# A change to a kernel

A Trainium2 kernel in raw Bass. Each change is traced through the code before it is run; then its result is given, and at the end why.

## The inputs

From the reference program:

~~~python
kernel_name = 'mk_flamingo_gated_d1_seqx_r4_baa6c3'
~~~

The reference program's inputs, by name, type and shape:

~~~text
x: float32 [64, 128, 256]
ctx_1024: float32 [64, 128, 256]
mask_BxS2_bf0: bool [64, 128]
g_xattn: float32 [1]
g_ffn: float32 [1]
L0_xattn_Wq: float32 [256, 1024]
L0_xattn_Wk: float32 [256, 1024]
L0_xattn_Wv: float32 [256, 1024]
L0_xattn_Wo: float32 [1024, 256]
L0_xattn_bo: float32 [256]
L0_ffn_w_gate: float32 [768, 256]
L0_ffn_w_up: float32 [768, 256]
L0_ffn_w_down: float32 [256, 768]
~~~

## The kernel

This version passes the check below. Parts that the changes do not touch are left out, as marked.

~~~python
from contextlib import ExitStack
import concourse.bass as bass
from concourse import mybir
ALU = mybir.AluOpType
ACT = mybir.ActivationFunctionType
F32 = mybir.dt.float32
F32R = mybir.dt.float32r
I16 = mybir.dt.int16
U16 = mybir.dt.uint16
U8 = mybir.dt.uint8
X = mybir.AxisListType.X
ABSMAX = bass.bass_isa.ReduceOp.absmax
P = 128
NB = 4
HD = 64
SCALE = HD ** -0.5
# ... lines 17 to 22 left out
def split(hi, lo):
    return [(hi, hi), (lo, hi), (hi, lo)]
def wait(eng, s, n):
    if not isinstance(n, int) or n > 0:
        eng.wait_ge(s, n)
def attention(nc, x, ctx, mask, g_xattn, wq, wk, wv, wo, bo, w_ffn, ident, x1_d, xn2_d, w_raw, amax_x):
    B, S, D = x.shape
# ... lines 30 to 35 left out
    T = NB * P
    VH = 512
    assert NC == 8 and INNER == 2 * VH
    YC = 3
    jobs = []
    for c in range(NC):
        jobs += [(c, "q", 0)]
        if c == NC - 1:
            jobs += [(c, "t", n) for n in range(KC)]
        jobs += [(c, "k", 0)]
        if c < 2:
            jobs += [(c, "v", 2 * c), (c, "v", 2 * c + 1)]
        elif c < 6:
            jobs += [(c, "v", NB + c - 2)]
        if c == YC:
            jobs += [(c, "y", 0), (c, "y", 1)]
    jobs += [(NC - 1, "t", n) for n in range(KC, 2 * KC)]
    NJ = len(jobs)
    FIRST = 2 * KC
    y_at = jobs.index((YC, "y", 0))
    last_k = jobs.index((NC - 1, "k", 0))
    assert NJ % 2 == 0 and FIRST % 2 == 0 and y_at % 2 == 0
    def first_job(n):
        return NJ - FIRST + n
    def jobs_of(c, kind):
        return [(i, n) for i, (cc, k, n) in enumerate(jobs) if cc == c and k == kind]
    def nth(g, i):
        if isinstance(g, int) and g == G:
            return i % 2, NJ // 2 * G - 1
        skipped = 0 if isinstance(g, int) and (g < 0 or (g == 0 and i < y_at)) else 1
        if isinstance(g, int) and g == G - 1 and i == last_k:
            skipped += KC // 2
        return i % 2, (FIRST + i) // 2 + (NJ // 2) * g - skipped
    with ExitStack() as st:
        def sb(name, shape, dt=F32):
            return st.enter_context(nc.sbuf_tensor(name, shape, dt))
        def sem(name):
            return st.enter_context(nc.semaphore(name))
        w_hi = [sb(f"w{n}_hi", [P, KC * INNER], F32R) for n in "qkvo"]
        w_lo = [sb(f"w{n}_lo", [P, KC * INNER], F32R) for n in "qkvo"]
        x_in = sb("x_in", [P, NB, D])
        ctx_in = sb("ctx_in", [P, NB, D])
        xn = sb("xn", [P, NB, D])
# ... lines 79 to 86 stand in the diff
        probT = sb("probT", [P, 2, NB, P])
        neg_max = sb("neg_max", [P, 2, NB])
        psums = sb("psums", [P, 2, NB])
        rsums = sb("rsums", [P, 2, NB])
        o_hi = sb("o_hi", [P, T], F32R)
        o_lo = sb("o_lo", [P, T], F32R)
        yT_sb = sb("yT_sb", [P, KC, T])
        mask_u8 = sb("mask_u8", [P, NB, P], U8)
        mask_add = sb("mask_add", [P, NB, P])
        causal = sb("causal", [P, P])
        x1 = sb("x1", [P, NB, D])
        xn2 = sb("xn2", [P, NB, D])
        bo_g = sb("bo_g", [P, D])
        tg = sb("tg", [P, 1])
        stats = sb("stats", [P, NB, 6])
        mean = sb("mean", [P, NB])
        stats2 = sb("stats2", [P, NB, 6])
        mean2 = sb("mean2", [P, NB])
        vare = sb("vare", [P, NB])
        vare2 = sb("vare2", [P, NB])
        m_sum, m_dif, v_sum, m_sq, v_eps = (sb(n, [P, NB]) for n in ("m_sum", "m_dif", "v_sum", "m_sq", "v_eps"))
        rstd = sb("rstd", [P, NB])
        rstd2 = sb("rstd2", [P, NB])
        mhalf = sb("mhalf", [P, NB])
        proj = [st.enter_context(nc.psum_tensor(f"proj{b}", [P, T], F32)) for b in range(2)]
        score = [st.enter_context(nc.psum_tensor(f"score{h}", [P, NB, P], F32)) for h in range(2)]
        trans = st.enter_context(nc.psum_tensor("trans", [P, NB, P], F32))
        pv = st.enter_context(nc.psum_tensor("pv", [P, NB, P], F32))
        yT = [st.enter_context(nc.psum_tensor(f"yT{n}", [P, T], F32)) for n in range(KC)]
        w_loaded = [sem(f"w{n}_loaded") for n in "qkvo"]
        w_high = sem("w_high")
        w_ready = sem("w_ready")
        small_loaded = sem("small_loaded")
        x_loaded = sem("x_loaded")
        ctx_loaded = sem("ctx_loaded")
        mask_loaded = sem("mask_loaded")
        ident_zero = sem("ident_zero")
        consts = sem("consts")
        gate_ready = sem("gate_ready")
        bo_ready = sem("bo_ready")
        stats_done = sem("stats_done")
        var_ready = sem("var_ready")
        rstd_ready = sem("rstd_ready")
        xn_ready = sem("xn_ready")
        xres_ready = sem("xres_ready")
        mask_ready = sem("mask_ready")
# ... lines 133 to 138 stand in the diff
        exp_done = sem("exp_done")
        recip_done = sem("recip_done")
        normed = sem("normed")
        transposed = sem("transposed")
        probT_copied = [sem(f"probT_copied{h}") for h in range(2)]
        pv_done = sem("pv_done")
        out_high = sem("out_high")
        out_split = sem("out_split")
        yT_copied = sem("yT_copied")
        wo_done = sem("wo_done")
        stats2_done = sem("stats2_done")
        var2_ready = sem("var2_ready")
        rstd2_ready = sem("rstd2_ready")
        xn2_ready = sem("xn2_ready")
        x1_stored = sem("x1_stored")
        xn2_stored = sem("xn2_stored")
        W1 = w_raw.shape[1] // 3
        NBLK = W1 // WBLOCK
        w_int = sb("w_int", [P, W1], I16)
        w_max = sb("w_max", [P, NBLK])
        w_scale = sb("w_scale", [P, NBLK])
        w_inv = sb("w_inv", [P, NBLK])
        ffn_loaded = sem("ffn_loaded")
        dequantised = sem("dequantised")
        def wait_x1(eng, g):
            if isinstance(g, int) and g == 0:
                return
            for i, n in jobs_of(YC, "y"):
                b, before = nth(g, i)
                eng.wait_ge(copied[b], before + 1)
        def drive(eng, step):
            for c in range(NC):
                step(0, c)
            with eng.Fori(1, G - 1) as i:
                for c in range(NC):
                    step(i, c)
            for c in range(NC):
# ... lines 176 to 187 left out
        def _(sp):
# ... lines 189 to 192 left out
            def load_mask(g):
                rows = mask[bass.ds(g * NB, NB)].rearrange("(o b) k -> o b k", o=1)
                sp.dma_start(mask_u8[:], rows.broadcast_to([P, NB, P])).then_inc(mask_loaded, 16)
# ... lines 196 to 214 left out
            def load_next(g):
                sp.wait_ge(mask_ready, g + 1)
                sp.wait_ge(projected[1], nth(g, 1)[1])
# ... lines 218 to 224 left out
            for n, w in enumerate(w_ffn):
# ... lines 226 to 235 left out
        def _(gp):
# ... lines 237 to 251 left out
            def step(g, c):
                u, new, soft, old, more = parts(g, c)
                if soft:
                    for h in range(2):
                        gp.wait_ge(recip_done, 2 * (u - 1) + h + 1)
                        pr = prob[:, (c + 1) % 2, h]
                        gp.tensor_tensor(pr, pr, rsums[:, h, :].rearrange("p (b o) -> p b o", o=1).broadcast_to([P, NB, P]),
                                         ALU.mult).then_inc(normed, 1)
                if c == YC and new:
                    gp.wait_ge(x_loaded, 16 * (g + 1))
                    wait_x1(gp, g)
                    gp.tensor_tensor(xres[:], x_in[:], bo_g[:].rearrange("p (o n) -> p o n", o=1).broadcast_to([P, NB, D]),
                                     ALU.add).then_inc(xres_ready, 1)
                if c == YC + 1 and new and not (isinstance(g, int) and g == 0):
                    make_rstd2(g - 1)
                if c == 5 and new and more:
                    make_rstd(g + 1)
            make_rstd(0)
            gp.wait_ge(gate_ready, 1)
            gp.tensor_scalar(bo_g[:], bo_g[:], tg[:, 0:1], None, ALU.mult).then_inc(bo_ready, 1)
            gp.wait_ge(bo_ready, 1)
            drive(gp, step)
            make_rstd2(G - 1)
        @block.scalar
        def _(act):
            def w_high_part(n):
                act.wait_ge(w_loaded[n], 16)
                nc.scalar.activation(w_hi[n][:], w_stage(n), ACT.Copy).then_inc(w_high, 1)
            def high(g, i, n):
                b, before = nth(g, i)
                act.wait_ge(projected[b], before + 1)
                nc.scalar.activation(t_hi[n // KC][:, n % KC, :], proj[b][:], ACT.Copy).then_inc(high_done, 1)
            def exps(u, c, h):
                wait(act, transposed, 2 * (u - 2) + h + 1)
                act.wait_ge(max_done, 2 * u + h + 1)
                wait(act, normed, 2 * (u - 1) + h + 1)
                for b in range(NB):
                    nc.scalar.activation(prob[:, c % 2, h, b, :], masked[:, h, b, :], ACT.Exp,
                                         bias=neg_max[:, h, b:b + 1],
                                         accum_out=psums[:, h, b:b + 1]).then_inc(exp_done, 1)
            def step(g, c):
                u, new, soft, old, more = parts(g, c)
                if new:
                    (i, _), = jobs_of(c, "q")
# ... lines 296 to 302 stand in the diff
                    for i, n in ts[:KC]:
                        high(g, i, n)
                if old:
                    act.wait_ge(transposed, 2 * (u - 2) + 1)
                    wait(act, pv_done, u - 2)
                    nc.scalar.activation(probT[:, 0], trans[:], ACT.Copy).then_inc(probT_copied[0], 1)
                if c == 2 and not (isinstance(g, int) and g == 0):
                    copy_y(g - 1)
                if soft:
                    exps(u - 1, c + 1, 0)
                if new:
                    (i, _), = jobs_of(c, "k")
# ... lines 315 to 321 stand in the diff
                    exps(u - 1, c + 1, 1)
                if nxt:
                    high(g, *ts[KC + 1])
                if old:
                    act.wait_ge(pv_done, u - 1)
                    wait(act, wo_done, u - 2)
                    nc.scalar.activation(o_hi[:], pv[:], ACT.Copy).then_inc(out_high, 1)
            def copy_y(g):
                act.wait_ge(wo_done, NC * (g + 1))
                wait_x1(act, g)
                for k in range(KC):
                    nc.scalar.activation(yT_sb[:, k, :], yT[k][:], ACT.Copy).then_inc(yT_copied, 1)
            w_high_part(0)
            w_high_part(1)
            for n in range(2 * KC):
                high(-1, first_job(n), n)
            w_high_part(2)
            act.wait_ge(small_loaded, 32)
            nc.scalar.activation(tg[:], tg[:], ACT.Tanh).then_inc(gate_ready, 1)
            w_high_part(3)
            drive(act, step)
        @block.vector
        def _(dve):
            def w_low_part(n):
                dve.wait_ge(w_high, n + 1)
                nc.vector.tensor_tensor(w_lo[n][:], w_stage(n), w_hi[n][:].bitcast(F32), ALU.subtract).then_inc(w_ready, 1)
            MOMENTS = NB + 6
            def moments(stats, mean, var_eps, done, n, ready):
                v = nc.vector
                dve.wait_ge(done, n)
                v.tensor_tensor(m_sum[:], stats[:, :, 1], stats[:, :, 4], ALU.add).then_inc(done, 1)
                v.tensor_tensor(m_dif[:], stats[:, :, 1], stats[:, :, 4], ALU.subtract).then_inc(done, 1)
                v.tensor_tensor(v_sum[:], stats[:, :, 2], stats[:, :, 5], ALU.add).then_inc(done, 1)
                dve.wait_ge(done, n + 3)
                v.tensor_scalar(mean[:], m_sum[:], 0.5, None, ALU.mult).then_inc(done, 1)
                v.tensor_tensor(m_sq[:], m_dif[:], m_dif[:], ALU.mult).then_inc(done, 1)
                v.tensor_scalar(v_eps[:], v_sum[:], 1.0 / D, EPS, ALU.mult, ALU.add).then_inc(done, 1)
                dve.wait_ge(done, n + 6)
                v.scalar_tensor_tensor(var_eps[:], m_sq[:], 0.25, v_eps[:], ALU.mult, ALU.add).then_inc(ready, 1)
            def layernorm_stats(g):
                dve.wait_ge(x_loaded, 16 * (g + 1))
                for b in range(NB):
                    nc.vector.bn_stats(stats[:, b, :], x_in[:, b, :]).then_inc(stats_done, 1)
            def layernorm_moments(g):
                moments(stats, mean, vare, stats_done, MOMENTS * g + NB, var_ready)
            def normalise(g):
                dve.wait_ge(rstd_ready, g + 1)
                for b in range(NB):
                    last = nc.vector.tensor_scalar(xn[:, b, :], x_in[:, b, :], mean[:, b:b + 1], rstd[:, b:b + 1],
                                                   ALU.subtract, ALU.mult)
                last.then_inc(xn_ready, 1)
            def low(g, i, n, high_before):
                b, before = nth(g, i)
# ... lines 375 to 383 stand in the diff
                        dve.wait_ge(scored, n)
                        wait(dve, exp_done, NB * (n - 2))
# ... lines 386 to 391 stand in the diff
                    dve.wait_ge(mask_loaded, 16 * (g + 1))
                    if isinstance(g, int) and g == 0:
                        dve.wait_ge(consts, 2)
                    nc.vector.scalar_tensor_tensor(mask_add[:], mask_u8[:], -FMAX,
                                                   causal[:].rearrange("p (o k) -> p o k", o=1).broadcast_to([P, NB, P]),
                                                   ALU.mult, ALU.min).then_inc(mask_ready, 1)
                    dve.wait_ge(mask_ready, g + 1)
                if old:
                    dve.wait_ge(transposed, 2 * (u - 2) + 2)
# ... lines 401 to 406 stand in the diff
                        cols = slice((n // NB) * VH, (n // NB + 1) * VH)
                        nc.vector.tensor_copy(v_sb[:, n % NB, cols], proj[b][:]).then_inc(copied[b], 1)
                if nxt:
                    low(g, *jobs_of(c, "t")[KC], 2 * KC * (g + 1) + KC)
                if c == 6 and new and more:
                    layernorm_moments(g + 1)
# ... lines 413 to 424 stand in the diff
                    dve.wait_ge(out_high, u - 1)
                    wait(dve, wo_done, u - 2)
                    nc.vector.tensor_tensor(o_lo[:], pv[:].rearrange("p b q -> p (b q)"), o_hi[:].bitcast(F32), ALU.subtract).then_inc(out_split, 1)
                if isinstance(g, int):
                    for work, n in beside.get((g, c), []):
                        work(n)
                if ys:
                    residual(g, 1)
                if c == YC + 1 and new and not (isinstance(g, int) and g == 0):
                    second_stats(g - 1)
                if c == 5 and new and more:
                    layernorm_stats(g + 1)
                if c == 6 and new and more:
                    normalise(g + 1)
                if c == YC + 3 and new and not (isinstance(g, int) and g == 0):
                    second_norm(g - 1)
                if c == NC - 1 and new and not (isinstance(g, int) and g == 0):
                    second_max(g - 1)
            def wide(a):
                return a[:].rearrange("p (a o) -> p a o", o=1).broadcast_to([P, NBLK, WBLOCK])
            def blocks(n):
                return w_raw[:, n * W1:(n + 1) * W1].rearrange("p (a b) -> p a b", b=WBLOCK)
            ints = w_int[:].rearrange("p (a b) -> p a b", b=WBLOCK)
            def weight_scales(n):
                dve.wait_ge(ffn_loaded, 48)
                wait(dve, dequantised, 5 * n)
                nc.vector.tensor_reduce(w_max[:], blocks(n), X, ALU.max, apply_absolute_value=True).then_inc(dequantised, 1)
                dve.wait_ge(dequantised, 5 * n + 1)
                nc.vector.tensor_scalar(w_scale[:], w_max[:], 1.0 / WQMAX, TINY, ALU.mult, ALU.max).then_inc(dequantised, 1)
                dve.wait_ge(dequantised, 5 * n + 2)
                nc.vector.reciprocal(w_inv[:], w_scale[:]).then_inc(dequantised, 1)
            def weight_ints(n):
                dve.wait_ge(dequantised, 5 * n + 3)
                nc.vector.tensor_tensor(ints, blocks(n), wide(w_inv), ALU.mult).then_inc(dequantised, 1)
            def weight_values(n):
                dve.wait_ge(dequantised, 5 * n + 4)
                nc.vector.tensor_tensor(blocks(n), ints, wide(w_scale), ALU.mult).then_inc(dequantised, 1)
# ... lines 462 to 464 left out
            def residual(g, n):
                dve.wait_ge(xres_ready, g)
                wait(dve, x1_stored, 16 * (g - 1))
                i, _ = jobs_of(YC, "y")[n]
                b, before = nth(g, i)
                dve.wait_ge(projected[b], before + 1)
                rows = slice(n * NB // 2, (n + 1) * NB // 2)
                nc.vector.scalar_tensor_tensor(x1[:, rows], proj[b][:].rearrange("p (b d) -> p b d", d=D), tg[:, 0:1],
                                               xres[:, rows], ALU.mult, ALU.add).then_inc(copied[b], 1)
# ... lines 474 to 478 left out
            def second_norm(g):
                dve.wait_ge(rstd2_ready, g + 1)
                wait(dve, xn2_stored, 16 * g)
                for b in range(NB):
                    nc.vector.tensor_scalar(xn2[:, b, :], x1[:, b, :], mean2[:, b:b + 1], rstd2[:, b:b + 1],
                                            ALU.subtract, ALU.mult).then_inc(xn2_ready, 1)
# ... lines 485 to 504 left out
        def _(pe):
            pe.wait_ge(consts, 1)
            def product(b, before, stat, mov, n=KC):
                wait(pe, copied[b], before)
                passes = [(k, s, m) for k in range(n) for s, m in split(0, 1)]
                for j, (k, s, m) in enumerate(passes):
                    last = nc.tensor.matmul(proj[b][:], stat(s, k), mov(m, k), start=(j == 0), stop=(j == len(passes) - 1))
                last.then_inc(projected[b], 1)
            def weights_left(g, c, i, n):
                b, before = nth(g, i)
                w, t = (w_hi[n], w_lo[n]), (t_hi[n], t_lo[n])
                product(b, before, lambda s, k: w[s][:, k * INNER + c * P:k * INNER + (c + 1) * P], lambda m, k: t[m][:, k, :])
            def value(g, i, n):
                b, before = nth(g, i)
                e, half = n % NB, n // NB
                t, w = (t_hi[1], t_lo[1]), (w_hi[2], w_lo[2])
                product(b, before, lambda s, k: t[s][:, k, e * P:(e + 1) * P],
                        lambda m, k: w[m][:, k * INNER + half * VH:k * INNER + (half + 1) * VH])
            def transpose_in(g, i, n):
                b, before = nth(g, i)
                if n == 0:
                    pe.wait_ge(xn_ready, g + 2)
                if n == KC:
                    pe.wait_ge(ctx_loaded, 16 * (g + 2))
                wait(pe, copied[b], before)
                src = (xn, ctx_in)[n // KC]
                for e in range(NB):
                    last = nc.tensor.transpose(proj[b][:, e * P:(e + 1) * P], src[:, e, (n % KC) * P:(n % KC + 1) * P], ident[:])
                last.then_inc(projected[b], 1)
            def transpose_prob(u, c, h):
                pe.wait_ge(normed, 2 * u + h + 1)
                wait(pe, probT_copied[1 - h], u + h)
                for b in range(NB):
                    last = nc.tensor.transpose(trans[:, b, :], prob[:, c % 2, h, b, :], ident[:])
                last.then_inc(transposed, 1)
            def times_v(u, c):
                for h in range(2):
                    pe.wait_ge(probT_copied[h], u + 1)
                wait(pe, out_split, u)
                for b in range(NB):
                    for h in range(2):
                        last = nc.tensor.matmul(pv[h * HD:(h + 1) * HD, b, :], v_sb[:, b, c * P + h * HD:c * P + (h + 1) * HD],
                                                probT[:, h, b, :], start=True, stop=True)
                last.then_inc(pv_done, 1)
            def scores(g, c, u):
                for kind in "qk":
                    (i, _), = jobs_of(c, kind)
                    b, before = nth(g, i)
                    pe.wait_ge(copied[b], before + 1)
# ... lines 554 to 565 stand in the diff
                for k in range(KC):
                    for j, (s, m) in enumerate(split(0, 1)):
                        at = c * D + k * P
                        last = nc.tensor.matmul(yT[k][:], w[s][:, at:at + P], o[m][:], start=(c == 0 and j == 0),
                                                stop=(c == NC - 1 and j == 2), skip_group_check=True)
                last.then_inc(wo_done, 1)
            def transpose_y(g, i, n):
                b, before = nth(g, i)
                pe.wait_ge(yT_copied, KC * g)
                wait(pe, copied[b], before)
                for e in range(2):
                    for k in range(KC):
                        last = nc.tensor.transpose(proj[b][:, (e * KC + k) * P:(e * KC + k + 1) * P],
                                                   yT_sb[:, k, (2 * n + e) * P:(2 * n + e + 1) * P], ident[:])
                last.then_inc(projected[b], 1)
            def step(g, c):
                u, new, soft, old, more = parts(g, c)
                co = (c - 2) % NC
                nxt = c == NC - 1 and new and more
                ts = jobs_of(c, "t")
                first = isinstance(g, int) and g == 0 and c == 0
                oldest = not isinstance(g, int) or 3 <= u < U + 3
                if first:
                    pe.wait_ge(w_ready, 1)
                if new:
                    weights_left(g, c, jobs_of(c, "q")[0][0], 0)
                if nxt:
                    transpose_in(g, *ts[0])
                if oldest and c != NC - 2:
                    if isinstance(g, int) and u == 3:
                        pe.wait_ge(w_ready, 4)
                    if c == 3:
                        wait(pe, yT_copied, KC * g)
                    out_product(u - 3, (c - 3) % NC)
                if nxt:
                    transpose_in(g, *ts[1])
                if old:
# ... lines 603 to 605 left out
                if new:
                    weights_left(g, c, jobs_of(c, "k")[0][0], 1)
# ... lines 608 to 615 left out
                if new:
                    for i, n in jobs_of(c, "v"):
                        value(g, i, n)
                ys = jobs_of(c, "y") if new and not (isinstance(g, int) and g == 0) else []
# ... lines 620 to 627 left out
                if new:
# ... lines 629 to 632 left out
            for i, n in jobs_of(YC, "y"):
# ... lines 634 to 650 left out
def product(nc, bank, stat, mov, KC):
    passes = [(k, s, m) for k in range(KC) for s, m in split(0, 1)]
    for j, (k, s, m) in enumerate(passes):
        last = nc.tensor.matmul(bank, stat(s, k), mov(m, k), start=(j == 0), stop=(j == len(passes) - 1))
    return last
def gate_products(nc, w_raw, ident, xn2_d, n_x_d, gate_d, wup, wd, n_x, xT, stage, amax_x, ext_gate, s_x, G):
    I, KC = wup[0].shape[2], wup[0].shape[1]
    D = KC * P
    IC, T = I // P, NB * P
    RING = IC
    W1 = IC * D
    with ExitStack() as st:
        def sb(name, shape, dt=F32):
            return st.enter_context(nc.sbuf_tensor(name, shape, dt))
        def sem(name):
            return st.enter_context(nc.semaphore(name))
# ... lines 667 to 671 left out
        ring = [st.enter_context(nc.psum_tensor(f"ring{n}", [P, T], F32)) for n in range(RING)]
        tr = [st.enter_context(nc.psum_tensor(f"tr{k}", [P, T], F32)) for k in range(KC)]
# ... lines 674 to 699 left out
        def _(sp):
# ... lines 701 to 724 left out
        def _(gp):
# ... lines 726 to 728 left out
        def _(act):
            for n in range(len(w_jobs)):
                act.wait_ge(w_transposed, n + 1)
                to, bank = weights(n, 0)
                nc.scalar.activation(to, bank, ACT.Copy).then_inc(w_high, 1)
            def quantise_x(t, b):
                wait(act, n_x_stored[b], 8 * (t - b))
                wait(act, x_ready, KC * (t - 1))
                for k in range(KC):
                    act.wait_ge(x_transposed, KC * t + k + 1)
                    nc.scalar.activation(n_x[:, b, k, :], tr[k][:], ACT.Copy, scale=inv_x[:, 0:1]).then_inc(x_int, 1)
                wait(act, product_done, IC * (t - 1))
                for k in range(KC):
                    act.wait_ge(x_int, KC * t + k + 1)
                    nc.scalar.activation(xT[b][0][:, k, :], n_x[:, b, k, :], ACT.Copy).then_inc(x_high, 1)
            def step(t, b, last):
                if not last:
                    quantise_x(t + 1, 1 - b)
                for n in range(IC):
# ... lines 748 to 751 left out
                    nc.scalar.activation(stage[b][:, n * T:(n + 1) * T], ring[n][:], ACT.Copy).then_inc(staged, 1)
# ... lines 753 to 756 left out
        def _(dve):
# ... lines 758 to 760 left out
            v.tensor_scalar(s_x[:], a2[:], 1.0 / QMAX, TINY, ALU.mult, ALU.max).then_inc(scale_step, 1)
            dve.wait_ge(scale_step, 1)
            v.reciprocal(inv_x[:], s_x[:]).then_inc(scale_step, 1)
            dve.wait_ge(scale_step, 2)
            for n in range(len(w_jobs)):
                dve.wait_ge(w_high, n + 1)
                to, bank = weights(n, 1)
                v.tensor_tensor(to, bank, weights(n, 0)[0].bitcast(F32), ALU.subtract).then_inc(w_copied, 1)
            def low(t, b):
                wait(dve, product_done, IC * (t - 1))
                for k in range(KC):
                    dve.wait_ge(x_high, KC * t + k + 1)
                    v.tensor_tensor(xT[b][1][:, k, :], n_x[:, b, k, :], xT[b][0][:, k, :].bitcast(F32), ALU.subtract).then_inc(x_ready, 1)
            def extremes(t, b, h):
                dve.wait_ge(staged, IC * t + (h + 1) * HI)
                for e, op in enumerate((ALU.max, ALU.min)):
                    v.tensor_reduce(ext_gate[:, e, bass.ds(2 * t + h, 1)], stage[b][:, h * HI * T:(h + 1) * HI * T],
# ... lines 778 to 786 left out
        def _(pe):
            for n, (kind, m, k, h) in enumerate(w_jobs):
# ... lines 789 to 816 left out
def gate_scales(nc, gate_d, last_gate, ext_gate, s_x, s_g, k_g, k_p, s_p, G, N):
    with ExitStack() as st:
        def sb(name, shape, dt=F32):
            return st.enter_context(nc.sbuf_tensor(name, shape, dt))
        def sem(name):
            return st.enter_context(nc.semaphore(name))
# ... lines 823 to 839 left out
        with ExitStack() as st1:
            block = st1.enter_context(nc.Block())
            @block.gpsimd
            def _(gp):
# ... lines 844 to 846 left out
            def _(act):
                act.wait_ge(step_done, 7)
                nc.scalar.activation(sig_top[:], n_top[:], ACT.Sigmoid, scale=s_g[:, 0:1]).then_inc(top_sig, 1)
            @block.vector
            def _(dve):
# ... lines 852 to 861 left out
                chain(v.tensor_scalar(a4[:], a3[:], s_x[:, 0:1], 1.0 / QMAX, ALU.mult, ALU.mult))
                chain(v.tensor_scalar(s_g[:], a4[:], TINY, None, ALU.max))
                chain(v.reciprocal(inv_g[:], s_g[:]))
                chain(v.tensor_scalar(k_g[:], inv_g[:], s_x[:, 0:1], None, ALU.mult))
                chain(v.tensor_scalar(unit_p[:], s_g[:], 1.0 / 65536.0, None, ALU.mult))
                chain(v.tensor_scalar(n_top[:], a2[:, 0:1], k_g[:, 0:1], None, ALU.mult))
                dve.wait_ge(top_sig, 1)
                chain(v.tensor_scalar(n_sig_top[:], sig_top[:], 65536.0, 65535.0, ALU.mult, ALU.min))
                chain(v.tensor_tensor(p_top[:], n_top[:], n_sig_top[:], ALU.mult))
                chain(v.tensor_scalar(silu_top[:], p_top[:], unit_p[:, 0:1], None, ALU.mult))
                v.tensor_scalar(slow[:], silu_top[:], NEGATIVE_SILU, None, ALU.is_lt).then_inc(slow_known, 1)
        with ExitStack() as st2:
# ... lines 874 to 880 left out
            loaded, rounded, sig_done, sig_int, prod_done, reduced, am_local, am_all = (
                st2.enter_context(nc.semaphore(n)) for n in
# ... lines 883 to 887 left out
            def _(sp):
# ... lines 889 to 896 left out
            def _(gp):
# ... lines 898 to 902 left out
            def _(act):
                act.wait_ge(slow_known, 1)
                with if_slow(act):
                    with act.Fori(0, G) as t:
                        act.wait_ge(loaded, 16 * t + 16)
                        nc.scalar.activation(n_g[:], gate[:], ACT.Copy, scale=k_g[:, 0:1]).then_inc(rounded, 1)
                        act.wait_ge(rounded, t + 1)
                        nc.scalar.activation(sig[:], n_g[:], ACT.Sigmoid, scale=s_g[:, 0:1]).then_inc(sig_done, 1)
            @block.vector
            def _(dve):
                v = nc.vector
                dve.wait_ge(slow_known, 1)
                with if_slow(dve):
                    v.memset(prod[:], 0.0).then_inc(prod_done, 1)
                    with dve.Fori(0, G) as t:
                        dve.wait_ge(sig_done, t + 1)
                        v.tensor_scalar(n_s[:], sig[:], 65536.0, 65535.0, ALU.mult, ALU.min).then_inc(sig_int, 1)
                        dve.wait_ge(sig_int, t + 1)
                        v.tensor_tensor(prod[:], n_g[:], n_s[:], ALU.mult).then_inc(prod_done, 1)
# ... lines 922 to 931 left out
                chain(v.tensor_scalar(a3[:], p_top[:], unit_p[:, 0:1], 1.0 / QMAX, ALU.mult, ALU.mult))
                chain(v.tensor_scalar(s_p[:], a3[:], TINY, None, ALU.max))
                chain(v.reciprocal(a4[:], s_p[:]))
                chain(v.tensor_scalar(k_p[:], a4[:], unit_p[:, 0:1], None, ALU.mult))
PAIRS = 3
def up_product(nc, pe, pair, wup, xT, reads, done):
    KC, T = wup[0].shape[1], NB * P
    for i in range(PAIRS):
        reads(i)
        for e in range(2):
            n = 2 * i + e
            last = product(nc, pair[i][:, e * T:(e + 1) * T], lambda s, k: wup[s][:, k, n * P:(n + 1) * P],
# ... lines 944 to 949 left out
def up_products(nc, n_x_d, gate_d, wup, n_x, xT, x_wide, gate, sig, stage, n_p, ahead, amax_up, s_g, k_g, k_p, G, IC):
    T = NB * P
    KC = wup[0].shape[1]
    H = IC * T // 2
    PN = 2 * T
    assert IC == 2 * PAIRS
    with ExitStack() as st:
        def sb(name, shape, dt=F32):
            return st.enter_context(nc.sbuf_tensor(name, shape, dt))
        def sem(name):
            return st.enter_context(nc.semaphore(name))
# ... lines 961 to 979 left out
        def _(sp):
# ... lines 981 to 1000 left out
        def _(gp):
            def step(t, b, last):
# ... lines 1003 to 1005 left out
                for k in range(KC):
                    gp.wait_ge(x_high, KC * (t - 1) + k + 1)
                    gp.tensor_tensor(xT[1 - b][1][:, k, :], x_wide[:, k, :], xT[1 - b][0][:, k, :].bitcast(F32), ALU.subtract).then_inc(x_ready, 1)
            two_buffers(gp, G, step)
            gp.wait_ge(ahead.widened, 1)
            for k in range(KC):
                gp.wait_ge(ahead.high, k + 1)
                gp.tensor_tensor(xT[1][1][:, k, :], x_wide[:, k, :], xT[1][0][:, k, :].bitcast(F32), ALU.subtract).then_inc(ahead.ready, 1)
        @block.scalar
        def _(act):
            def high(t, b):
                act.wait_ge(x_loaded[b], 8 * t + 8 * b)
                wait(act, x_ready, KC * (t - 1))
                nc.scalar.activation(x_wide[:], n_x[:, 1 - b], ACT.Copy).then_inc(x_widened, 1)
                wait(act, product_done, PAIRS * (t - 1))
                for k in range(KC):
                    nc.scalar.activation(xT[1 - b][0][:, k, :], n_x[:, 1 - b, k, :], ACT.Copy).then_inc(x_high, 1)
            def round_gate(t, h):
                wait(act, gate_loaded[h], 16 * t)
                wait(act, silu_int[h], t)
                nc.scalar.activation(n_g[:, h], gate[:, h], ACT.Copy, scale=k_g[:, 0:1]).then_inc(rounded[h], 1)
            def sigmoid(t, h):
                act.wait_ge(rounded[h], t + 1)
                wait(act, sig_int[h], t)
                nc.scalar.activation(sig[:, h], n_g[:, h], ACT.Sigmoid, scale=s_g[:, 0:1]).then_inc(sig_done[h], 1)
            def step(t, b, last):
# ... lines 1032 to 1036 left out
                else:
                    act.wait_ge(ahead.loaded[0], 16)
                    act.wait_ge(x_ready, KC * (G - 1))
                    nc.scalar.activation(x_wide[:], n_x[:, 1], ACT.Copy).then_inc(ahead.widened, 1)
                    act.wait_ge(product_done, PAIRS * (G - 1))
                    for k in range(KC):
                        nc.scalar.activation(xT[1][0][:, k, :], n_x[:, 1, k, :], ACT.Copy).then_inc(ahead.high, 1)
                if kept(t):
                    for i in range(PAIRS):
                        act.wait_ge(product_done, PAIRS * t + i + 1)
                        nc.scalar.activation(stage[b][:, i * PN:(i + 1) * PN], pair[i][:], ACT.Copy).then_inc(staged, 1)
            two_buffers(act, G, step)
        @block.vector
        def _(dve):
            v = nc.vector
            def silu(t, h):
                dve.wait_ge(sig_done[h], t + 1)
                wait(dve, silu_int[h], t)
                v.tensor_scalar(n_s[:, h], sig[:, h], 65536.0, 65535.0, ALU.mult, ALU.min).then_inc(sig_int[h], 1)
                dve.wait_ge(sig_int[h], t + 1)
                v.scalar_tensor_tensor(n_p[:, bass.ds(t, 1), h * H:(h + 1) * H].rearrange("p o n -> p (o n)"), n_g[:, h], k_p[:, 0:1],
                                       n_s[:, h], ALU.mult, ALU.mult).then_inc(silu_int[h], 1)
# ... lines 1059 to 1074 left out
        def _(pe):
# ... lines 1076 to 1079 left out
def hidden_max(nc, n_x_d, n_u_d, wup, n_x, xT, x_wide, up, n_u, hid, n_p, ahead, prefetch, amax_up, amax_hid, s_x, s_p, s_hid, G, N):
    KC, T = wup[0].shape[1], NB * P
    PN = 2 * T
    x_loaded, x_widened, x_high, x_ready = ahead.loaded, ahead.widened, ahead.high, ahead.ready
    with ExitStack() as st:
        def sb(name, shape, dt=F32):
            return st.enter_context(nc.sbuf_tensor(name, shape, dt))
        def sem(name):
            return st.enter_context(nc.semaphore(name))
# ... lines 1089 to 1109 left out
        def _(sp):
# ... lines 1111 to 1131 left out
        def _(gp):
            gp.wait_ge(amax_local, 1)
            gp.partition_all_reduce(a2[:], a1[:], P, ABSMAX).then_inc(amax_all, 1)
            def step(t, b, last):
# ... lines 1136 to 1138 left out
                for k in range(KC):
                    gp.wait_ge(x_high, KC * (t - 2) + k + 1)
                    gp.tensor_tensor(xT[1 - b][1][:, k, :], x_wide[:, k, :], xT[1 - b][0][:, k, :].bitcast(F32), ALU.subtract).then_inc(x_ready, 1)
            skip_two(gp, G, step)
        @block.scalar
        def _(act):
            def high(t, b):
                act.wait_ge(x_loaded[b], 8 * (t - b))
                wait(act, x_ready, KC * (t - 2))
                nc.scalar.activation(x_wide[:], n_x[:, 1 - b], ACT.Copy).then_inc(x_widened, 1)
                wait(act, product_done, PAIRS * (t - 3))
                for k in range(KC):
                    nc.scalar.activation(xT[1 - b][0][:, k, :], n_x[:, 1 - b, k, :], ACT.Copy).then_inc(x_high, 1)
            def step(t, b, last):
                wait(act, stored[b], 8 * (t - b))
                wait(act, hid_done, PAIRS * (t - 1))
                for i in range(PAIRS):
                    part = slice(i * PN, (i + 1) * PN)
# ... lines 1157 to 1161 left out
                    nc.scalar.activation(n_u[:, b, part], source, ACT.Copy, scale=k_u[:, 0:1]).then_inc(up_int, 1)
# ... lines 1163 to 1167 left out
        def _(dve):
# ... lines 1169 to 1171 left out
            v.tensor_scalar(a3[:], a2[:], s_x[:, 0:1], 1.0 / QMAX, ALU.mult, ALU.mult).then_inc(scale_step, 1)
# ... lines 1173 to 1175 left out
            v.reciprocal(r_u[:], s_u[:]).then_inc(scale_step, 1)
            dve.wait_ge(scale_step, 3)
            v.tensor_scalar(k_u[:], r_u[:], s_x[:, 0:1], None, ALU.mult).then_inc(scale_step, 1)
            v.tensor_tensor(s_hid[:], s_p[:], s_u[:], ALU.mult).then_inc(scale_step, 1)
            def step(t, b, last):
                def part(i):
                    return slice(i * PN, (i + 1) * PN)
                def times(i):
# ... lines 1184 to 1186 left out
                    v.tensor_tensor(hid[:, part(i)], n_p[:, bass.ds(slot(t), 1), part(i)].rearrange("p o n -> p (o n)"),
                                    n_u[:, b, part(i)], ALU.mult).then_inc(hid_done, 1)
# ... lines 1189 to 1200 left out
        def _(pe):
# ... lines 1202 to 1218 left out
def down_products(nc, loads, g_ffn, ident, n_h, yT_sb, res, n_p, wd, out, amax_hid, s_hid, G, IC):
    D = wd[0].shape[1] // IC
    KC, T = D // P, NB * P
    HJ = IC // 2
    H = HJ * T
    n_u, x1, n_u_loaded, x1_loaded, load, load_x1 = loads
    with ExitStack() as st:
        def sb(name, shape, dt=F32):
            return st.enter_context(nc.sbuf_tensor(name, shape, dt))
        def sem(name):
            return st.enter_context(nc.semaphore(name))
# ... lines 1230 to 1239 left out
        yT = [[st.enter_context(nc.psum_tensor(f"yT5{b}{k}", [P, T], F32)) for k in range(KC)] for b in range(2)]
# ... lines 1241 to 1256 left out
        def _(sp):
# ... lines 1258 to 1280 left out
        def _(gp):
# ... lines 1282 to 1284 left out
        def _(act):
            act.wait_ge(tg_loaded, 16)
            nc.scalar.activation(tg[:], tg[:], ACT.Tanh).then_inc(tg_ready, 1)
            def high(t, h):
                act.wait_ge(rounded, 2 * t + h + 1)
                wait(act, half_done, 2 * (t - 1) + h + 1)
                nc.scalar.activation(h_hi[:, h], n_h[:, h], ACT.Copy).then_inc(high_done, 1)
            def copy_y(t, b):
                act.wait_ge(half_done, 2 * t + 2)
                wait(act, transposed, t)
                for k in range(KC):
                    nc.scalar.activation(yT_sb[:, k, :], yT[b][k][:], ACT.Copy).then_inc(yT_copied, 1)
# ... lines 1297 to 1306 left out
        def _(dve):
# ... lines 1308 to 1310 left out
            v.tensor_scalar(a3[:], a2[:], s_hid[:, 0:1], 1.0 / QMAX, ALU.mult, ALU.mult).then_inc(scale_step, 1)
# ... lines 1312 to 1314 left out
            v.reciprocal(r_o[:], s_o[:]).then_inc(scale_step, 1)
            dve.wait_ge(scale_step, 3)
            v.tensor_scalar(k_o[:], r_o[:], s_hid[:, 0:1], None, ALU.mult).then_inc(scale_step, 1)
            dve.wait_ge(scale_step, 4)
            def quantise(t, b, h):
# ... lines 1320 to 1322 left out
                v.scalar_tensor_tensor(n_h[:, h], n_p[:, bass.ds(t, 1), h * H:(h + 1) * H].rearrange("p o n -> p (o n)"), k_o[:, 0:1],
                                       n_u[b][:, h * H:(h + 1) * H], ALU.mult, ALU.mult).then_inc(rounded, 1)
            def low(t, h):
                dve.wait_ge(high_done, 2 * t + h + 1)
                v.tensor_tensor(h_lo[:, h], n_h[:, h], h_hi[:, h].bitcast(F32), ALU.subtract).then_inc(low_done, 1)
            def result(t, b):
# ... lines 1329 to 1331 left out
                for h in range(2):
                    rows = slice(h * NB // 2, (h + 1) * NB // 2)
                    last_op = v.scalar_tensor_tensor(res[b][:, rows], y[b][:, rows], y_scale[:, 0:1], x1[b][:, rows], ALU.mult, ALU.add)
# ... lines 1335 to 1349 left out
            v.tensor_tensor(y_scale[:], s_o[:], tg[:], ALU.mult).then_inc(scale_step, 1)
# ... lines 1351 to 1354 left out
        def _(pe):
            def half(t, b, h):
# ... lines 1357 to 1360 left out
                for k in range(KC):
                    for j in range(HJ):
                        for n, (w, m) in enumerate(split(0, 1)):
                            at = (h * HJ + j) * D + k * P
                            last = nc.tensor.matmul(yT[b][k][:], wd[w][:, at:at + P], parts[m][:, h, j * T:(j + 1) * T],
# ... lines 1366 to 1382 left out
def program(nc, x, ctx, mask, g_xattn, g_ffn, wq, wk, wv, wo, bo, w_gate, w_up, w_down, out):
    B, S, D = x.shape
    I = w_up.shape[0]
    G, IC, KC, T = B // NB, I // P, D // P, NB * P
    N = IC * T
# ... lines 1388 to 1392 left out
    n_x_d = dram("n_x_d", (P, G, D // P, T), I16)
    gate_d = dram("gate_d", (P, G, N))
    n_u_d = dram("n_u_d", (P, G, IC * T), I16)
    with ExitStack() as st:
        def sb(name, shape, dt=F32):
            return st.enter_context(nc.sbuf_tensor(name, shape, dt))
# ... lines 1399 to 1408 left out
        with ExitStack() as st1:
            def sb1(name, shape, dt=F32, side="left"):
                return st1.enter_context(nc.sbuf_tensor(name, shape, dt, side=side))
            wup = [sb1(f"wup_{n}", [P, KC, I], F32R) for n in ("hi", "lo")]
            n_x = sb1("n_x", [P, 2, KC, T], I16)
            xT = [[sb1(f"xT{n}{b}", [P, KC, T], F32R) for n in ("hi", "lo")] for b in range(2)]
# ... lines 1415 to 1418 left out
            x_wide = w_raw[:, N:N + KC * T].rearrange("p (k n) -> p k n", k=KC)
# ... lines 1420 to 1433 left out
        yT_sb = w_raw[:, 0:KC * T].rearrange("p (k n) -> p k n", k=KC)
# ... lines 1435 to 1453 left out
~~~

## The check

Each version is built for the chip and then run in the instruction-level simulator with its race detector on. The run must end, and the outputs must be finite and agree with the reference within bounds. A version can fail by a data race, a semaphore race, a deadlock, NaN or inf, wrong values, a read of memory that it has not written, or a refusal by the build. The simulator fills memory that was never written with NaN and refuses most reads of bytes that still belong to an earlier tile.

## Change 1, to the kernel above

~~~diff
--- before.py
+++ after.py
@@ -79,8 +79,7 @@
         xres = sb("xres", [P, NB, D])
         t_hi = [sb(f"t{n}_hi", [P, KC, T], F32R) for n in "xc"]
         t_lo = [sb(f"t{n}_lo", [P, KC, T], F32R) for n in "xc"]
-        qT = sb("qT", [P, T])
-        kT = sb("kT", [P, T])
+        q_hi, q_lo, k_hi, k_lo = (sb(n, [P, T], F32R) for n in ("q_hi", "q_lo", "k_hi", "k_lo"))
         v_sb = sb("v_sb", [P, NB, INNER])
         masked = sb("masked", [P, 2, NB, P])
         prob = sb("prob", [P, 2, 2, NB, P])
@@ -133,6 +132,7 @@
         projected = [sem(f"projected{b}") for b in range(2)]
         copied = [sem(f"copied{b}") for b in range(2)]
         high_done = sem("high_done")
+        qk_high = sem("qk_high")
         scored = sem("scored")
         masked_done = sem("masked_done")
         max_done = sem("max_done")
@@ -296,7 +296,7 @@
                     b, before = nth(g, i)
                     act.wait_ge(projected[b], before + 1)
                     wait(act, scored, 2 * u)
-                    nc.scalar.activation(qT[:], proj[b][:], ACT.Copy, scale=SCALE).then_inc(copied[b], 1)
+                    nc.scalar.activation(q_hi[:], proj[b][:], ACT.Copy, scale=SCALE).then_inc(qk_high, 1)
                 nxt = c == NC - 1 and new and more
                 ts = jobs_of(c, "t")
                 if nxt:
@@ -315,7 +315,7 @@
                     b, before = nth(g, i)
                     act.wait_ge(projected[b], before + 1)
                     wait(act, scored, 2 * u)
-                    nc.scalar.activation(kT[:], proj[b][:], ACT.Copy).then_inc(copied[b], 1)
+                    nc.scalar.activation(k_hi[:], proj[b][:], ACT.Copy).then_inc(qk_high, 1)
                 if nxt:
                     high(g, *ts[KC])
                 if soft:
@@ -375,9 +375,16 @@
                 dve.wait_ge(high_done, high_before + 1)
                 nc.vector.tensor_tensor(t_lo[n // KC][:, n % KC, :], proj[b][:], t_hi[n // KC][:, n % KC, :].bitcast(F32),
                                         ALU.subtract).then_inc(copied[b], 1)
+            def low_q(g, c, u):
+                (i, _), = jobs_of(c, "q")
+                b, _ = nth(g, i)
+                dve.wait_ge(qk_high, 2 * u + 1)
+                nc.vector.scalar_tensor_tensor(q_lo[:], proj[b][:], SCALE, q_hi[:].bitcast(F32), ALU.mult, ALU.subtract).then_inc(copied[b], 1)
             def step(g, c):
                 u, new, soft, old, more = parts(g, c)
                 nxt = c == NC - 1 and new and more
+                if new and not soft:
+                    low_q(g, c, u)
                 if soft:
                     for h in range(2):
                         n = 2 * (u - 1) + h + 1
@@ -386,6 +393,8 @@
                         nc.vector.tensor_tensor(masked[:, h], score[h][:], mask_add[:], ALU.add).then_inc(masked_done, 1)
                         dve.wait_ge(masked_done, n)
                         nc.vector.tensor_reduce(neg_max[:, h, :], masked[:, h], X, ALU.max, negate=True).then_inc(max_done, 1)
+                        if new and h == 0:
+                            low_q(g, c, u)
                         if nxt:
                             low(g, *jobs_of(c, "t")[h], 2 * KC * (g + 1) + h)
                 if c == 0 and new:
@@ -401,6 +410,11 @@
                     wait(dve, pv_done, u - 2)
                     nc.vector.tensor_copy(probT[:, 1], trans[:]).then_inc(probT_copied[1], 1)
                 if new:
+                    (i, _), = jobs_of(c, "k")
+                    b, _ = nth(g, i)
+                    dve.wait_ge(qk_high, 2 * u + 2)
+                    nc.vector.tensor_tensor(k_lo[:], proj[b][:], k_hi[:].bitcast(F32), ALU.subtract).then_inc(copied[b], 1)
+                if new:
                     for i, n in jobs_of(c, "v"):
                         b, before = nth(g, i)
                         dve.wait_ge(projected[b], before + 1)
@@ -413,12 +427,14 @@
                 ys = c == YC and new and not (isinstance(g, int) and g == 0)
                 if ys:
                     residual(g, 0)
+                def reciprocals(h):
+                    n = 2 * (u - 1) + h + 1
+                    dve.wait_ge(exp_done, NB * n)
+                    wait(dve, normed, n - 2)
+                    nc.vector.reciprocal(rsums[:, h, :], psums[:, h, :]).then_inc(recip_done, 1)
                 if soft:
-                    for h in range(2):
-                        n = 2 * (u - 1) + h + 1
-                        dve.wait_ge(exp_done, NB * n)
-                        wait(dve, normed, n - 2)
-                        nc.vector.reciprocal(rsums[:, h, :], psums[:, h, :]).then_inc(recip_done, 1)
+                    reciprocals(0)
+                    reciprocals(1)
                 if nxt:
                     low(g, *jobs_of(c, "t")[KC + 1], 2 * KC * (g + 1) + KC + 1)
                 if old:
@@ -554,12 +570,14 @@
                 for h in range(2):
                     wait(pe, masked_done, 2 * (u - 1) + h + 1)
                 rows = [slice(h * HD, (h + 1) * HD) for h in range(2)]
+                q, k = (q_hi, q_lo), (k_hi, k_lo)
                 for b in range(NB):
-                    for h in range(2):
-                        last = nc.tensor.matmul(score[h][:, b, :], qT[rows[h], b * P:(b + 1) * P], kT[rows[h], b * P:(b + 1) * P],
-                                                start=True, stop=True)
-                        if b == NB - 1:
-                            last.then_inc(scored, 1)
+                    cols = slice(b * P, (b + 1) * P)
+                    for n, (sp, mp) in enumerate(split(0, 1)):
+                        for h in range(2):
+                            last = nc.tensor.matmul(score[h][:, b, :], q[sp][rows[h], cols], k[mp][rows[h], cols], start=(n == 0), stop=(n == 2))
+                            if b == NB - 1 and n == 2:
+                                last.then_inc(scored, 1)
             def out_product(u, c):
                 pe.wait_ge(out_split, u + 1)
                 w, o = (w_hi[3], w_lo[3]), (o_hi, o_lo)
~~~

### Trace

1. The diff in order.
 - Buffers: `qT`, `kT` go; `q_hi, q_lo, k_hi, k_lo`, each `[P, T]` F32R, come.
 - New semaphore `qk_high`.
 - ScalarE q copy: writes `q_hi` with SCALE and increments `qk_high` instead of `copied[b]`.
 - ScalarE k copy: writes `k_hi` and increments `qk_high`.
 - VectorE: new `low_q`, called at step start when not soft, otherwise inside the h loop at h == 0.
 - VectorE: `k_lo` written before the v copies.
 - VectorE: reciprocals moved into a helper, same order.
 - TensorE: `scores` makes three passes per (b, h) into `score[h]`, start at n == 0, stop at n == 2, `scored` at b == 3, n == 2.

2. Space. The banks are proj 2, score 2, trans 1, pv 1 and yT KC, so eight banks bound KC at 2. `assert y_at % 2 == 0` agrees with KC = 2: jobs are c0 4, c1 4, c2 3, c3 q, k, v, giving y_at = 14. T = 512, so each tensor is 2 KiB and growth is 4 KiB per partition. The visible attention tensors come to about 156 KiB (weights 64, v_sb 16, t 16, q and k 8, prob 8, the rest 44), with `w_int` 3 and `w_raw` 18 for W1 = 1536. That is about 177 KiB against about 208 usable. Some outer allocations are left out; the printed sum leaves about 30 KiB.

3. Operands. `low_q` reads `proj[b]` in PSUM and `q_hi` in SBUF: one PSUM tensor input, which the Trainium skill's PSUM page allows. `k_lo` likewise. The result is proj*SCALE - q_hi, the exact complement of what ScalarE rounded. In `scores`, both operands of each matmul are F32R with K = 64 rows at start partition 0 or 64, both operands on the same rows, and output 128 partitions by 128 columns. All four halves are written under F32R names, so no unrounded F32 bytes feed an F32R matmul. The Trainium skill gives no rule against a 64-row float32r operand.

4. Do the three passes accumulate correctly? Order for b = 0: (hi,hi) h0, h1; (lo,hi) h0, h1; (hi,lo) h0, h1. `score[0]` and `score[1]` are separate banks, so the starts of the two heads do not touch each other's bits. At b = 1 the start clears the whole bank's bits, but b = 0's group is already complete and its data stays. For b = 3 the last write of each head carries `scored`: two increments per unit, as before. The two row tiles write different banks, so there is no row-tile collision. Closed by `for b` outside `for n`.

5. `qk_high` counts. ScalarE alone increments: q of unit u makes 2u+1, k makes 2u+2. Unit 0: 1, 2. Unit 9 (g = 1, c = 1): 19, 20. Last unit U-1: 2U-1, 2U. `low_q` waits 2u+1 and `k_lo` waits 2u+2. Each unit with `new` runs each exactly once: u = 0 is not soft and takes the first call; u >= 1 is soft and takes the h == 0 call. With u = U `new` is false and neither runs. The counts match.

6. `copied` counts. Previously q and k increments came from ScalarE; now they come from VectorE through the same `b = i % 2`, one each, so totals agree with `nth`. Could increments of one bank come out of job order? A product into bank b waits `copied[b] >= before`, so only one job per bank is outstanding. VectorE's own order is q, k, v, y for ordinary c, and q, t0, t1, k, t2, t3 for c = 7, which is the job order. Closed.

7. Reuse of `q_hi` and `q_lo`. Reader: scores(u-1). ScalarE has `wait(act, scored, 2 * u)`, satisfied only after both heads of unit u-1 finish. `low_q` itself has waited on only the first head's `scored`, 2(u-1)+1, in that loop. Is `q_lo` then overwritten under head 1's matmuls? It waits for `qk_high` 2u+1, which ScalarE raises after the scored 2u wait, so the order is transitive. The same holds for `k_lo` through 2u+2. The overwrite of `q_hi` at u+1 against VectorE's read: scores(u) waits `copied[b] >= before + 1`, raised by `low_q`, then `scored` leads to ScalarE. Ordered.

8. PSUM bank sharing. ScalarE reads `proj[b]`, completes and increments; VectorE then reads; only then does `copied[b]` release TensorE. No two engines are in that bank at once. TensorE's RAW on `q_hi` passes through `qk_high` and `copied`. Closed.

9. Deadlock at `low_q`, middle step u = 9. VectorE stands after head 0's max. It needs ScalarE's q of unit 9: `projected` of q, the first product of TensorE step 9, and scored 18, from scores(8). scores(8) needs `masked_done` up to 16, raised by VectorE in step 8, and q, k of unit 8, copied in step 8. ScalarE's step-8 tail needs max_done of unit 7 and `pv_done` 7, all from step 8 or earlier. None needs head 1's masking of unit 8. Closed.

10. Step c = 7 with `nxt`. q and t1 share a bank, t0 is in the other. TensorE does q, t0, out_product, then t1, which waits for q's `copied`. VectorE runs `low_q` before `low(t0)`, so t1 is released; `low(t1)` follows at h = 1. Had `low_q` stood after head 1's block, t1 would be stuck; it stands earlier.

11. Deadlock at `k_lo`. ScalarE reaches k after `exps(u-1, c+1, 0)`, which needs max_done 2(u-1)+1, transposed 2(u-2)+1 and normed of unit u-2, all available. `k_lo` stands behind VectorE's `wait_ge(transposed, 2 * (u - 2) + 2)`. So k's release now depends on head 1's probability transpose, which it formerly did not. Does a TensorE instruction before that transpose wait for k's copy? The candidates are the second v at c = 0 and 1 (same bank as k) and t3 at c = 7. The calls of `transpose_prob` for head 1 and of t3 are in left-out lines around the k product. If head 1's transpose precedes the v jobs and t3, there is no cycle; ScalarE's order (k, t2, head 1 exps, t3) and VectorE's order (probT[1], k, v, t2, reciprocals, t3) fit that placement. Not proven by the printed lines.

12. First trip. At u = 0, VectorE blocks in `low_q` and then `k_lo`, which need weights 0 and 1. Could a low part of weight 1 sit behind them in `beside`? The existing v copies of step (0, 0) already block there on v products, which follow k on TensorE and use weight 2, so those parts must run earlier. Weight 3 is needed only at `u == 3`.

13. Later VectorE work. `reciprocals(0)` and `(1)` keep waits 4n on `exp_done`. Head 1's exps on ScalarE follow the k copy and need no `k_lo`. scores(u) waits for both copies, both raised before VectorE's next scored wait. In the last group t jobs vanish, and `last_k` only changes `before`; `b` remains i % 2, the bank used.

14. Weighing. Counts, banks, accumulation and reuse all close. The riskiest new access is the `q_lo` write while head 1 of the previous unit may still be reading; `wait(act, scored, 2 * u)` followed by `qk_high` closes it. What remains is the unseen placement of TensorE's head 1 transpose relative to users of k's bank, where the surrounding order suggests safety. Three-pass products follow the precision scheme of the other projections, so values should agree. The forecast is a pass.

Verdict before the run: it passes the check (chance of passing: 83 in 100).

### Result

The version passed the check.

## Why change 1 passed

A near version deadlocked:

~~~text
DeadlockException: Deadlock detected!
simulate(): machine quiescent with 41 timeline(s) still parked — deadlock:
  core 0 I-1179: parked on SemWait { wait: SyncWait { sync_type: semaphore, id: 121, ant_name: Some("projected1"), wait_mode: sem_ge_imm, wait_value: Some(4), wait_reg: None }, receive_overhead_ns: 7 }
  core 0 I-148: parked on SemWait { wait: SyncWait { sync_type: semaphore, id: 130, ant_name: Some("recip_done"), wait_mode: sem_ge_imm, wait_value: Some(1), wait_reg: None }, receive_overhead_ns: 35 }
[cut]
~~~

From that version to this one:

~~~diff
--- before.py
+++ after.py
@@ -376,7 +376,14 @@
                 nc.vector.tensor_tensor(t_lo[n // KC][:, n % KC, :], proj[b][:], t_hi[n // KC][:, n % KC, :].bitcast(F32),
                                         ALU.subtract).then_inc(copied[b], 1)
+            def low_q(g, c, u):
+                (i, _), = jobs_of(c, "q")
+                b, _ = nth(g, i)
+                dve.wait_ge(qk_high, 2 * u + 1)
+                nc.vector.scalar_tensor_tensor(q_lo[:], proj[b][:], SCALE, q_hi[:].bitcast(F32), ALU.mult, ALU.subtract).then_inc(copied[b], 1)
             def step(g, c):
                 u, new, soft, old, more = parts(g, c)
                 nxt = c == NC - 1 and new and more
+                if new and not soft:
+                    low_q(g, c, u)
                 if soft:
                     for h in range(2):
@@ -387,11 +394,8 @@
                         dve.wait_ge(masked_done, n)
                         nc.vector.tensor_reduce(neg_max[:, h, :], masked[:, h], X, ALU.max, negate=True).then_inc(max_done, 1)
+                        if new and h == 0:
+                            low_q(g, c, u)
                         if nxt:
                             low(g, *jobs_of(c, "t")[h], 2 * KC * (g + 1) + h)
-                if new:
-                    (i, _), = jobs_of(c, "q")
-                    b, _ = nth(g, i)
-                    dve.wait_ge(qk_high, 2 * u + 1)
-                    nc.vector.scalar_tensor_tensor(q_lo[:], proj[b][:], SCALE, q_hi[:].bitcast(F32), ALU.mult, ALU.subtract).then_inc(copied[b], 1)
                 if c == 0 and new:
                     dve.wait_ge(mask_loaded, 16 * (g + 1))
@@ -406,4 +410,9 @@
                     wait(dve, pv_done, u - 2)
                     nc.vector.tensor_copy(probT[:, 1], trans[:]).then_inc(probT_copied[1], 1)
+                if new:
+                    (i, _), = jobs_of(c, "k")
+                    b, _ = nth(g, i)
+                    dve.wait_ge(qk_high, 2 * u + 2)
+                    nc.vector.tensor_tensor(k_lo[:], proj[b][:], k_hi[:].bitcast(F32), ALU.subtract).then_inc(copied[b], 1)
                 if new:
                     for i, n in jobs_of(c, "v"):
@@ -426,10 +435,4 @@
                 if soft:
                     reciprocals(0)
-                if new:
-                    (i, _), = jobs_of(c, "k")
-                    b, _ = nth(g, i)
-                    dve.wait_ge(qk_high, 2 * u + 2)
-                    nc.vector.tensor_tensor(k_lo[:], proj[b][:], k_hi[:].bitcast(F32), ALU.subtract).then_inc(copied[b], 1)
-                if soft:
                     reciprocals(1)
                 if nxt:
~~~

The place that could most easily break is the order of VectorE's bank-1 work. In `jobs`, step (0, 0) holds q, k, v0, v1 as jobs 0 to 3, so k and v1 share `proj[1]`. The v1 product first does `wait(pe, copied[b], before)` with before = (4 + 3) // 2 = 3, and only k's copy brings `copied[1]` to 3. VectorE then waits for `projected[1]` >= 4 before copying v1. In this version `k_lo`, which raises `copied[b]`, precedes the v loop.

The near version put it after `reciprocals(0)`, behind the v copies. VectorE would wait for v1, v1 for `copied[1]`, and that increment stood behind VectorE's own wait. The message's `projected1`, value 4, fits this exactly; that I-1179 is this wait is likely, as no engine is named. `recip_done` >= 1 is GpSimd at u = 1, likely downstream.

The q move avoids a second cycle, not run: in step c = 7 jobs 24 (q) and 26 (t1) share bank 0, while the near version placed `q_lo` after `low` of t1. Now `low_q` runs at h == 0.

The deciding rule comes from the code: each bank's release must stand on VectorE's queue before its wait for that bank's next job. The strict FIFO of that queue is in the Trainium skill's tensor-engine page.

On a chip. No chip run of this version is shown, and a pass in the simulator leaves that open.

The trace in hindsight. The forecast was right. Step 6 decided it: VectorE's order "is the job order". Step 10 found the c = 7 cycle that the near version also has.
Step 11, "transposed 2(u-2)+1", is false for `exps(u-1, c+1, 0)`: it needs 2(u-3)+1; the other value belongs to the probT copy.
Step 11, "The candidates are the second v", leaves out y0 at c = 3: from g = 1 job 14 shares bank 0 with k, job 12.
Step 14 ranked the `q_lo` overwrite riskiest; the k-before-v1 order was never followed to a cycle.
Steps 5, 11 and 12 rested on left-out lines (`parts`, the head 1 transpose, `beside`). The pass settles that the space suffices and, in the simulator only, that these orders do not deadlock.

To carry over. When the release of a shared PSUM bank moves to another engine's queue, list the jobs by bank and check that each release stands before that queue's wait for the next job in the same bank.
